# A change to a kernel

A Trainium2 kernel in raw Bass. Each change is traced through the code before it is run; then its result is given, and at the end why.

## The inputs

From the reference program:

~~~python
kernel_name = 'mk_xattn_ffn_d1_seqx_r8_f3c8b1'
~~~

The reference program's inputs, by name, type and shape:

~~~text
x: float32 [64, 64, 256]
ctx_2048: float32 [64, 64, 256]
L0_xattn_Wq: float32 [64, 64]
L0_xattn_bq: float32 [64]
L0_xattn_Wk: float32 [64, 64]
L0_xattn_bk: float32 [64]
L0_xattn_Wv: float32 [64, 64]
L0_xattn_bv: float32 [64]
L0_xattn_Wo: float32 [64, 64]
L0_xattn_bo: float32 [64]
L0_ffn_Wr: float32 [16, 256]
L0_ffn_bias: float32 [16]
L0_ffn_Wg: float32 [16, 256, 128]
L0_ffn_Wu: float32 [16, 256, 128]
L0_ffn_Wd: float32 [16, 128, 256]
L0_ffn_sWg: float32 [256, 128]
L0_ffn_sWu: float32 [256, 128]
L0_ffn_sWd: float32 [128, 256]
~~~

## The kernel

This version passes the check below. Parts that the changes do not touch are left out, as marked.

~~~python
import itertools
from contextlib import ExitStack
import concourse.bass as bass
from concourse import mybir
ALU = mybir.AluOpType
ACT = mybir.ActivationFunctionType
AX = mybir.AxisListType
F32 = mybir.dt.float32
BF16 = mybir.dt.bfloat16
I32 = mybir.dt.int32
class Step:
    def __init__(self, r, i=None, turn=4):
        self.r, self.i, self.turn = r, i, turn
    def batch(self, off=0):
        return self.r + off if self.i is None else self.turn * self.i + (self.r + off)
    def pair(self, off=0):
        h = (self.r + off) // 2
        return h if self.i is None else self.turn // 2 * self.i + h
    def mod(self, n, off=0):
        return (self.r + off) % n
    def odd_pair(self, off=0):
        return (self.r + off) // 2 % 2
    def value(self, per_batch, add):
        v = per_batch * self.r + add
        return v if self.i is None else (self.turn * per_batch) * self.i + v
    def pairs(self, off, per=1, add=0):
        v = per * ((self.r + off) // 2) + add
        return v if self.i is None else (self.turn // 2 * per) * self.i + v
    def turns(self, off, n, per, add=0):
        v = per * ((self.r + off) // n) + add
        return v if self.i is None else (self.turn // n * per) * self.i + v
    def has(self, off, n=64):
        return self.i is not None or 0 <= self.r + off < n
def wait(eng, sem, value, most=None):
    if isinstance(value, int):
        if most is not None:
            value = min(value, most)
        if value <= 0:
            return
    eng.wait_ge(sem, value)
def xattn_moe(nc, x, ctx_in, w6, bias6, rope, ident_in, w_router, b_router, w_gu, w_down,
              shared_gu, shared_down, counts, below, out):
    NB, C, T = 64, 64, 256
    P = 128
    H, D = 8, 8
    ORDER = (0, 2, 4, 6, 1, 3, 5, 7)
    NP = NB // 2
    PARTS = 3
    KR = PARTS * PARTS * D
    MROW = 96
    SCALE = float(D) ** -0.5
    EPS = 1e-5
    E, I = 16, 128
    TT = NP
# ... lines 55 to 75 left out
    def slots_for(g):
        return (2 * P * first_of(g + 1) + E * (P - 1)) // P
    LATE_COPY = 28
    PLACED = [(8 * g + 17, 6) for g in range(6)] + [(62, 6), (66, 1), (69, 2)]
# ... lines 80 to 86 stand in the diff
        def psum(name):
            return stack.enter_context(nc.psum_tensor(name, [P, 512], F32))
        def sem(name):
            return stack.enter_context(nc.semaphore(name))
# ... lines 91 to 98 stand in the diff
        ident_b = sb("ident_b", [P, P], BF16)
        eps = sb("eps", [P, 1])
        st1 = sb("st1", [P, 2, 6])
        mv1 = sb("mv1", [P, NP, 2])
        std1 = sb("std1", [P, NP])
        rstd1 = sb("rstd1", [P, NP])
        shift1 = sb("shift1", [P, NP])
        xn = sb("xn", [P, 2, T])
        work = sb("work", [P, 4, 2, T])
        rc, rs, qk, rest = [work[:, i] for i in range(4)]
        parts_sb = sb("parts_sb", [P, 2 * 2 * PARTS * T], BF16)
        parts = parts_sb[:].rearrange("p (n s k t) -> p n s k t", n=2, s=2, k=PARTS)
        QK = sb("QK", [P, 8, H, T], BF16)
        Q = [QK[:, i] for i in range(4)]
        K = [QK[:, 4 + i] for i in range(4)]
        M = sb("M", [P, 2, 2 * H])
        Mb = sb("Mb", [P, 2, 2, 2 * H], BF16)
        Mt = sb("Mt", [4 * H, 2, P], BF16)
        wide = sb("wide", [P, 8 * ROW])
        V = [wide[:, 1024 * i:1024 * i + 1024].rearrange("p (s b h e) -> p s b h e", s=2, b=2, h=H) for i in range(2)]
        Pr = [sb(f"Pr{i}", [P, 2 * T]) for i in range(H)]
        Vcols = [wide[:, 1024 * i:1024 * i + 1024] for i in range(2)]
        O = sb("O", [P, T])
        rden = sb("rden", [P, 16])
        On = [sb(f"On{i}", [P, 2, P]) for i in range(2)]
        OT = sb("OT", [P, T])
# ... lines 125 to 143 left out
        CU = sb("CU", [P, GROUPS + 1, W])
# ... lines 145 to 147 left out
        slot = sb("slot", [P, 2, TT], I32)
        small = sb("small", [P, 3, E])
        base, fill_at, ones = small[:, 0], small[:, 1].bitcast(I32), small[:, 2, 0:1]
# ... lines 151 to 166 left out
        ar = [OT[:, P * i:P * i + P] for i in range(2)]
# ... lines 168 to 172 left out
        bank_a = psum("bank_a")
        bank_b = psum("bank_b")
        tile_bank = (bank_a, bank_b)
        up_bank, mid_bank, down_bank = bank_st, (bank_o, bank_s[2]), bank_s[0:2]
        taken = [((n - 11) % 16 % 3, 1)[(n - 11) % 16 == 15] for n in range(2 * H)]
        S_BANK = (taken[:H], taken[H:])
        S_BACK = [[next(d for d in range(1, 9) if taken[H * m + k - d] == taken[H * m + k]) for k in range(H)]
                  for m in range(2)]
        s_x = [sem(f"s_xin{g}") for g in range(8)]
        s_w = sem("s_w")
        s_zero = sem("s_zero")
        s_pad = sem("s_pad")
        s_padc = sem("s_padc")
        s_wd = sem("s_wd")
        s_ck = [sem(f"s_ck{i}") for i in range(2)]
        s_cv = [sem(f"s_cv{i}") for i in range(2)]
        s_ptw = [sem(f"s_ptw{i}") for i in range(4)]
        s_stk = [sem(f"s_stk{i}") for i in range(4)]
        s_mr = [sem(f"s_mr{i}") for i in range(2)]
# ... lines 192 to 194 left out
        s_rstd1 = sem("s_rstd1")
        s_rc1 = sem("s_rc1")
        s_xn = sem("s_xn")
# ... lines 198 to 203 stand in the diff
        s_p2 = sem("s_p2")
        s_pt = sem("s_pt")
        s_S = sem("s_S")
# ... lines 207 to 221 left out
        s_WO = sem("s_WO")
# ... lines 223 to 227 left out
        s_bo = sem("s_bo")
# ... lines 229 to 249 left out
        s_const = sem("s_const")
# ... lines 251 to 278 left out
        def steps(eng, step, first=FIRST, loop=LOOP, last=LAST, turn=4):
            for b in range(first, loop[0] if loop else last):
                step(Step(b, None, turn))
            if not loop:
                return
            with eng.Fori(loop[0] // turn, loop[1] // turn) as i:
                for r in range(turn):
                    step(Step(r, i, turn))
            for b in range(loop[1], last):
                step(Step(b, None, turn))
# ... lines 289 to 291 left out
        PAD = 64
        MINUS = -1.0058441162109375
        Qf, Kf = [q.bitcast(F32) for q in Q], [k.bitcast(F32) for k in K]
# ... lines 295 to 311 left out
        def fill_rows(half, engine):
            _, rows = nc.values_load_multi_w_load_instructions(
                fill_at[0:1, E // 2 * half:E // 2 * (half + 1)], engines=[engine], min_val=0, max_val=BLANK - P,
                skip_runtime_bounds_check_because="a region's first row and a count of at most 4096")
            return rows
        def apart(eng):
            eng.wait_ge(s_w, 48)
        block = stack.enter_context(nc.Block())
        @block.sync
        def _(sp):
            def load_x(g):
                sp.dma_start(X[:, 4 * g:4 * g + 4, :],
# ... lines 324 to 334 stand in the diff
                if not isinstance(index, int):
                    sp.compute_val(index)
                return index
            def load(dst, sems, at, off, pair):
                p = at.odd_pair(off)
                sp.dma_start(dst[:, p:p + 1, :].rearrange("p a t -> p (a t)"),
                             ctx_in.rearrange("(n p) t -> n p t", p=P)[bass.ds(pair, 1), :, :]
                             .rearrange("n p t -> (n p) t")).then_inc(sems[p], 16)
            def weights(n):
# ... lines 344 to 350 left out
                if n == 2:
                    sp.wait_ge(s_blank, 2)
                    sp.dma_start(slots[BLANK:BLANK + P, :], blank).then_inc(s_fill, 16)
# ... lines 354 to 360 stand in the diff
                sp.wait_ge(s_ST, H * NB)
                for e in range(0, E, 4):
                    for c in range(2):
                        sp.dma_start(wgu[:, e:e + 4, c, :],
                                     w_gu.rearrange("e (c p) i -> p e c i", p=P)[:, e:e + 4, c, :]).then_inc(s_gu, 16)
            def step(at):
                if at.i is None and at.r == -7:
                    for g in range(1, 8):
                        load_x(g)
                if at.i is None and 0 <= at.r < 4:
                    weights(at.r)
                if at.i is None and at.r == 60:
                    late_weights()
                if at.i is None and at.r == DRAIN:
                    expert_weights()
                if at.r % 2 == 0 and at.has(8):
                    pair = known(at.pair(8))
                    alone(s_proj, at.value(1, 6))
                    load(ctx_k, s_ck, at, 8, pair)
                if at.r % 2 == 0 and at.has(4):
                    pair = known(at.pair(4))
                    alone(s_vp, at.pairs(4, add=-1))
# ... lines 383 to 403 stand in the diff
                    alone(s_tme, at.value(1, 2))
                    c = at.mod(4, 1)
                    m = at.mod(2, 1)
                    sp.dma_start(Q[c][MROW:MROW + 2].rearrange("r h t -> r (h t)"), Mt[:, m, :]).then_inc(s_mr[m], 16)
                if at.has(5):
# ... lines 409 to 421 stand in the diff
                sp.dma_start(slots[bass.ds(row, P), :], blank).then_inc(s_fill, 16)
            def feed(at):
                if at.has(0, NS):
                    read = known(at.value(1, -7))
                    row = early[at.r] if at.i is None and at.r < 8 else nc.values_load(first_row[0:1, bass.ds(at.batch(), 1)], engines=[mybir.EngineType.SP],
# ... lines 427 to 429 left out
                    sp.dma_start(xg[:, at.mod(8), :], slots[bass.ds(row, P), :]).then_inc(s_xg[at.mod(8)], 16)
# ... lines 431 to 437 left out
            sp.wait_ge(s_PV, 2 * NB)
# ... lines 439 to 472 left out
                sp.wait_ge(s_o[i], 16 * ((GROUPS - i + 1) // 2))
        @block.gpsimd
        def _(pool):
# ... lines 476 to 481 stand in the diff
            pool.wait_ge(s_zero, len(pieces))
            nc.gpsimd.memset(blank, 0.0).then_inc(s_blank, 1)
            pool.wait_ge(s_blank, 1)
            nc.gpsimd.iota(blank[:, T:T + 1].bitcast(mybir.dt.int32), pattern=[[0, 1]], base=2 * TT * P,
                           channel_multiplier=1).then_inc(s_blank, 1)
            pool.wait_ge(s_blank, 2)
            nc.gpsimd.memset(ring[:, :, T + 1:ROW], 0.0).then_inc(s_id, 1)
            nc.gpsimd.iota(tile_no[:, 0:1].bitcast(I32), pattern=[[0, 1]], base=0,
                           channel_multiplier=1).then_inc(s_const, 1)
            numbered = [1]
            def number(g, k):
                first = GROUP * g % RING
                if GROUP * g < LATE_COPY:
                    wait(pool, (s_second, s_first)[k], 16 * GROUP * (g - 2 if k == 0 else g + 1))
                else:
# ... lines 497 to 502 left out
            def scatter(g, k, first, end):
# ... lines 504 to 506 left out
                for n in range(first, end):
                    row = (n + GROUP * k if n >= LATE_COPY else n) % RING
                    pool.indirect_dma_start(
                        out=slots, out_offset=bass.IndirectOffsetOnAxis(ap=slot[:, k, n:n + 1], axis=0),
                        in_=ring[:, row, :], in_offset=None).then_inc((s_first, s_second)[k], 16)
            def step(at):
                if at.r % 2 == 0 and at.has(-4):
                    p = at.odd_pair(-4)
                    y, t = vv[:, p, 3:4], newton[:, 0:1]
                    if at.pair(-4) % GROUP == 0:
                        wait(pool, s_second, 16 * (at.pair(-4) - RING + GROUP))
# ... lines 518 to 520 left out
                    nc.gpsimd.tensor_tensor(t, mv2[:, p, 0:1], y, ALU.mult).then_inc(s_nw, 1)
                    wait(pool, s_nw, at.pairs(-4, 3, 2))
                    nc.gpsimd.tensor_tensor(vv[:, p, 0:1], newton[:, 2:3], t, ALU.subtract).then_inc(s_nw, 1)
# ... lines 524 to 528 left out
                if at.r in STORES and at.r < DRAIN:
                    nc.gpsimd.memset(stored, 0.0).then_inc(s_stored, 1)
                if at.has(6):
                    p, h = at.odd_pair(6), at.mod(2)
# ... lines 533 to 544 stand in the diff
                    wait(pool, s_TM, at.value(1, 1))
                    nc.gpsimd.tensor_tensor(Mb[:, c, 0, :], M[:, c, :], newton[:, 2:3].to_broadcast([P, 2 * H]),
                                            ALU.subtract).then_inc(s_hi, 1)
                    wait(pool, s_hi, at.value(1, 3))
                    nc.gpsimd.tensor_tensor(Mb[:, c, 1, :], M[:, c, :], Mb[:, c, 0, :],
# ... lines 550 to 556 stand in the diff
            for k in range(2):
                scatter(8, k, 30, 32)
            def put(at):
                if at.has(-4, NS):
                    wait(pool, s_ye, at.value(1, -3))
                    pool.indirect_dma_start(
                        out=results, out_offset=bass.IndirectOffsetOnAxis(
                            ap=ids_out[:, at.mod(8, -4):at.mod(8, -4) + 1], axis=0),
                        in_=ys[at.mod(8, -4)], in_offset=None,
                        bounds_check=2 * TT * P - 1, oob_is_err=False).then_inc(s_put[at.mod(8, -4)], 16)
# ... lines 567 to 572 stand in the diff
            def shared_silu(n):
                wait(act, s_sa, n - 1)
# ... lines 575 to 585 stand in the diff
                for k in range(H):
                    if at.has(0):
                        wait(act, s_ST, at.value(8, k + 1))
                        if k % 4 == 0:
                            wait(act, s_PV, at.value(2, -1 + k // 4))
                        nc.scalar.activation(Pr[k][:], bank_st[k % 2][:], ACT.Exp, scale=SCALE).then_inc(s_exp, 1)
                    if k == 1 and at.r % 2 == 0 and at.has(6):
                        p, pair = at.odd_pair(6), at.pair(6)
                        act.wait_ge(s_rstd1, 1 if at.i is None and pair < 4 else 2)
                        wait(act, s_proj, at.value(1, 3))
                        apart(act)
# ... lines 597 to 602 stand in the diff
                        wait(act, s_second, 16 * (at.pair(-4) // GROUP * GROUP - RING + GROUP))
                        apart(act)
                        nc.scalar.activation(ring[:, at.pair(-4) % RING, 0:T], X[:, bass.ds(at.pair(-4), 1), :].rearrange("p a t -> p (a t)"),
                                             ACT.Identity, scale=vv[:, p, 3:4], bias=vv[:, p, 0:1]).then_inc(s_xs, 1)
                    if k == 7 and at.r in (65, 66):
# ... lines 608 to 610 left out
                        nc.scalar.activation(ring[:, first + GROUP:first + GROUP + 2, 0:T],
                                             ring[:, first:first + 2, 0:T], ACT.Copy).then_inc(s_xc, 1)
                    if k == 2 and at.has(1):
                        m = at.mod(2, 1)
                        wait(act, s_TM, at.value(1, 2))
                        wait(act, s_mr[m], at.turns(1, 2, 16))
                        nc.scalar.activation(Mt[:, m, :], bank_a[:].bitcast(BF16)[0:4 * H, 0:P], ACT.Copy).then_inc(s_tme, 1)
                    if k == 2 and at.has(-1):
                        wait(act, s_PV, at.value(2, 0))
                        wait(act, s_T1, at.value(1, -1))
                        nc.scalar.activation(O[:], bank_o[:, 0:T], ACT.Copy).then_inc(s_Oe, 1)
                    if k == 0 and at.r % 2 == 1 and at.has(1):
                        wait(act, s_vp, at.pairs(1, add=1))
                        wait(act, s_PV, at.pairs(1, 4, -4))
                        nc.scalar.activation(
                            V[at.odd_pair(1)][:].rearrange("p s b h e -> p (s b h) e")[:, :, 0:D],
                            bank_a[:].rearrange("p (g e) -> p g e", e=D)[:, 0:32, :], ACT.Copy).then_inc(s_Ve, 1)
                    if k == 7 and at.r % 2 == 0 and at.has(-2):
                        wait(act, s_BT, at.pairs(-2, add=1))
                        wait(act, s_WO, at.pairs(-2))
                        nc.scalar.activation(OT[:], bank_b[:, 0:T], ACT.Copy).then_inc(s_BTe, 1)
                    if k == 0 and at.r % 2 == 0 and at.has(-6):
                        wait(act, s_xt, at.pairs(-6, add=1))
                        nc.scalar.activation(xT_all[:, at.pair(-6)], bank_b[:, 0:2 * P].rearrange("p (c n) -> p c n", c=2),
                                             ACT.Copy).then_inc(s_xte, 1)
# ... lines 636 to 641 left out
                    if (at.r, k) in ((69, 7), (70, 1)):
                        for row in fills[0:E // 4] if at.r == 69 else fills[E // 4:]:
                            act.dma_start(slots[bass.ds(row, P), :], blank).then_inc(s_fill, 16)
# ... lines 645 to 648 left out
            def tile(at, n, base):
                if at.has(0, n):
                    implied(act, at, s_g, at.value(1, base - 1))
                    wait(act, s_t, at.value(1, base + 1))
                    nc.scalar.activation(xTs[at.mod(2)][:], tile_bank[at.mod(2)][:, 0:2 * P]
                                         .rearrange("p (c n) -> p c n", c=2), ACT.Copy).then_inc(s_te, 1)
                if at.has(-3, n):
                    if at.i is None and at.r == 3:
# ... lines 657 to 659 left out
                    nc.scalar.activation(aT[at.mod(2, -3)][:, 0:P], mid_bank[at.mod(2, -3)][:, 0:P],
                                         ACT.Copy).then_inc(s_he, 1)
                if at.has(-1, n):
                    if at.i is None and at.r == 1:
# ... lines 664 to 666 left out
                    nc.scalar.activation(sg[:, at.mod(2, -1), 0:I], up_bank[at.mod(2, -1)][:, 0:I],
# ... lines 668 to 670 left out
            for n in range(EARLY, TT):
                shared_silu(n)
        @block.vector
        def _(dve):
# ... lines 675 to 681 stand in the diff
                    if p < end:
                        if p % 4 == 0 or p == first:
                            dve.wait_ge(s_x[p // 4], 16)
# ... lines 685 to 689 left out
            def scales(first, end):
# ... lines 691 to 693 left out
                nc.vector.scalar_tensor_tensor(shift1[:, first:end], mv1[:, first:end, 0], -1.0,
                                               rstd1[:, first:end], ALU.mult, ALU.mult).then_inc(s_rstd1, 1)
            stats(0, 4)
            dve.wait_ge(s_w, 48)
            nc.vector.tensor_copy(ident_b[:], ident[:]).then_inc(s_bo, 1)
            scales(0, 4)
            dve.wait_ge(s_bo, 2)
            nc.vector.tensor_tensor(beff[:], bank_a[:, 0:1], bias[:, 4:5], ALU.add).then_inc(s_beff, 1)
# ... lines 702 to 716 left out
            def constants():
# ... lines 718 to 724 left out
                nc.vector.tensor_scalar(base, cnt[:, 0:E], 1024.0, float(REGION), ALU.add, ALU.mult).then_inc(s_const, 1)
# ... lines 726 to 728 left out
            def route(g, n):
                first, size = first_of(g), SIZES[g]
                tiles, cols = slice(first, first + size), E * size
                cu, last = CU[:, g], n - 12 - size
# ... lines 733 to 755 left out
                if n >= 12 and last < 0:
                    j = n - 12
                    to = cu[:, E * j + E:E * j + 2 * E] if j < size - 1 else CU[:, g + 1, 0:E]
# ... lines 759 to 784 left out
            def shared_products(n, first, end):
                if first <= n - 1 < end:
# ... lines 787 to 789 left out
                    nc.vector.tensor_tensor(aT[j % 2][:, 0:P], sg[:, j % 2, 0:I], up_bank[j % 2][:, I:2 * I],
                                            ALU.mult).then_inc(s_sa, 1)
# ... lines 792 to 796 left out
            def tables(n):
# ... lines 798 to 803 left out
                if n == 1:
                    nc.vector.tensor_copy(fill_at, bank_a[:, 256 - E:256]).then_inc(s_fill_at, 1)
# ... lines 806 to 828 left out
                if n == 11:
                    op = nc.vector.scalar_tensor_tensor(tab_f[:, 1:2], tile_no[:, 1:2], float(P), tab_f[:, 1:2],
                                                        ALU.mult, ALU.add)
# ... lines 832 to 835 left out
            def variance(pair):
                wait(dve, s_mv2, pair + 1)
                nc.vector.tensor_scalar(vv[:, pair % 2, 0:1], mv2[:, pair % 2, 1:2], EPS, None, ALU.add).then_inc(s_guess, 1)
            rest_of_pairs = {-6: (4, 6), -5: (6, 14), -4: (14, 23), -3: (23, NP)}
            def step(at):
                for k in range(H):
# ... lines 842 to 845 left out
                    if at.has(2):
                        c = at.mod(2)
# ... lines 848 to 853 left out
                    if k == 2 and at.r % 2 == 1 and at.has(-3):
                        pair = at.pair(-3)
                        xp = X[:, bass.ds(pair, 1), :].rearrange("p a t -> p (a t)")
                        wait(dve, s_WO, at.pairs(-3, add=1))
                        nc.vector.scalar_tensor_tensor(xp, bank_b[:, 0:T], beff[:, 0:1], xp,
                                                       ALU.add, ALU.add).then_inc(s_x2, 1)
                    if k == 3 and at.r % 2 == 1 and at.has(-3):
                        nc.vector.bn_stats(st2[:], X[:, bass.ds(at.pair(-3), 1), :]
                                           .rearrange("p a t -> p (a t)")).then_inc(s_st2, 1)
                    if k == 4 and at.r % 2 == 1 and at.has(-3):
                        nc.vector.bn_aggr(mv2[:, at.odd_pair(-3), :], st2[:]).then_inc(s_mv2, 1)
                    if k == 0 and at.r % 2 == 0 and at.has(-4) and at.pair(-4) < NP - 1:
                        variance(at.pair(-4))
                    if (at.r, k) == (65, 5):
                        variance(NP - 1)
                    if k == 2 and at.r % 2 == 0 and at.has(-6):
                        if at.i is None and at.r == 6:
# ... lines 871 to 874 left out
                        nc.vector.tensor_tensor(LG[:, bass.ds(E * at.pair(-6), E)], bank_b[:, 0:E],
                                                br[:], ALU.add).then_inc(s_lge, 1)
                    if k == 4 and at.has(6):
# ... lines 878 to 886 stand in the diff
                        o = o.rearrange("p a j (g e) -> p a j g e", g=2)
                        wait(dve, s_T1, at.value(1, 0))
                        wait(dve, s_On, at.value(1, -1))
                        nc.vector.reciprocal(rden[:].rearrange("p (a j g) -> p a j g", a=2, g=2),
                                             o[:, :, :, :, D]).then_inc(s_rc, 1)
                        wait(dve, s_rc, at.value(1, 0))
                        half = at.mod(2, -1)
                        if half == 0:
                            wait(dve, s_BT, at.pairs(-1, add=-1))
                        nc.vector.tensor_tensor(
                            On[at.odd_pair(-1)][:, :, C * half:C * half + C]
                            .rearrange("p a (j g e) -> p a j g e", g=2, e=D), o[:, :, :, :, 0:D],
                            rden[:].rearrange("p (a j g o) -> p a j g o", a=2, g=2, o=1)
                            .to_broadcast([P, 2, H // 2, 2, D]),
                            ALU.mult).then_inc(s_On, 1)
# ... lines 902 to 908 left out
                    if (at.r, k) == (70, 6):
                        dve.wait_ge(s_tabt, 1)
                        nc.vector.tensor_copy(table[:], bank_a[0:1, 2 * P:4 * P].rearrange("p (a n) -> p a n", a=2)).then_inc(s_owner, 1)
                    if (at.r, k) == (71, 1):
                        dve.wait_ge(s_PV, 2 * NB)
                        dve.wait_ge(s_BT, NP)
                        nc.vector.tensor_tensor(prob[:, 1, :], m1[:, 1, :], m1[:, 0, :], ALU.subtract)
                        nc.vector.tensor_tensor(by_expert(Lm), by_expert(LG), over_experts(m1[:, 0, :]),
                                                ALU.subtract).then_inc(s_ex, 1)
                if at.i is None and at.r in rest_of_pairs:
                    stats(*rest_of_pairs[at.r])
                if at.i is None and at.r == 0:
                    scales(4, NP)
            steps(dve, step)
            def product(at, n, base):
                if at.has(-1, n):
                    implied(dve, at, s_h, at.value(1, base - 2))
                    wait(dve, s_si, at.value(1, base))
                    nc.vector.tensor_tensor(ar[at.mod(2, -1)][:], sg[:, at.mod(2, -1), 0:I],
                                            up_bank[at.mod(2, -1)][:, I:2 * I], ALU.mult).then_inc(s_a, 1)
            def slot_products(at):
                product(at, NS, 0)
                if at.has(-1, NS):
                    wait(dve, s_put[at.mod(8, -1)], at.turns(-1, 8, 16))
                    nc.vector.tensor_copy(ids_out[:, at.mod(8, -1):at.mod(8, -1) + 1],
                                          xg[:, at.mod(8, -1), T:T + 1].bitcast(I32)).then_inc(s_idc, 1)
                if at.has(-4, NS):
                    wait(dve, s_d, at.value(1, -3))
                    implied(dve, at, s_put[at.mod(8, -4)], at.turns(-4, 8, 16))
                    nc.vector.tensor_copy(ys[at.mod(8, -4)], down_bank[at.mod(2)][:, 0:T]).then_inc(s_ye, 1)
            def gates(n):
# ... lines 940 to 944 left out
                if n == 2:
                    then(nc.vector.tensor_tensor(prob[:, 1, :], prob[:, 0, :], prob[:, 3, :], ALU.mult))
# ... lines 947 to 950 left out
                if n == 5:
                    nc.vector.tensor_tensor(gate[:, 0, :], prob[:, 3, :], prob[:, 0, :], ALU.mult)
                    then(nc.vector.tensor_tensor(gate[:, 1, :], prob[:, 1, :], prob[:, 0, :], ALU.mult))
            def combine(g, j):
# ... lines 955 to 961 left out
                nc.vector.scalar_tensor_tensor(X[:, p, :], pair_in[:, g % 3, k, n, :], gate[:, k, p:p + 1], X[:, p, :],
                                               ALU.mult, ALU.add).then_inc((s_hs, s_comb)[k], 1)
# ... lines 964 to 978 left out
                shared_products(n, EARLY, TT)
            for g in range(7, GROUPS):
                for j in range(2 * SIZES[g]):
# ... lines 982 to 990 stand in the diff
                    wait(pe, sem_, value, most)
            def readers(at, bank):
                even = at.r % 2 == 0
                if bank is bank_a:
                    return ((s_tme, at.value(1, 1), NB), (s_On, at.value(1, -1), NB),
                            (s_Ve, at.pairs(0 if even else 1, add=1), NP))
                last, norm = (-4, -8) if even else (-3, -7)
                return ((s_rope, at.value(1, 6), NB), (s_BTe, at.pairs(last, add=1), NP),
                        (s_x2, at.pairs(-4 if even else -5, add=1), NP),
                        (s_xte, at.pairs(norm if even else -7, add=1), NP), (s_lge, at.pairs(norm, add=1), NP))
            def shared_matmuls(n, first, end):
                if first <= n < end:
                    wait(pe, s_sa, n - 1)
                    wait(pe, s_xte, n + 1)
                    for u in range(2):
                        for c in range(2):
                            last = nc.tensor.matmul(up_bank[n % 2][:, I * u:I * u + I], sgu[:, c, I * u:I * u + I],
                                                    xT_all[:, n, c, :], start=(c == 0), stop=(c == 1))
                    last.then_inc(s_sg, 1)
# ... lines 1010 to 1015 left out
            def values(at, group):
# ... lines 1017 to 1021 left out
                b = at.mod(2, off)
                for chunk in range(2):
                    for j in range(4):
                        first = 32 * (H * (2 * chunk + b) + 2 * j + group) - (D + 1) * group
                        last = nc.tensor.matmul(bank_o[32 * j:32 * j + 32, 0:T],
                                                Vcols[at.odd_pair(off)][:, first:first + 32],
                                                Pr[4 * group + j][:, T * chunk:T * chunk + T],
                                                start=(group == 0 and chunk == 0), stop=(group == 1 and chunk == 1))
                last.then_inc(s_PV, 1)
            def step(at):
                even = at.r % 2 == 0
                for k in range(H):
                    if at.has(2):
                        c = at.mod(4, 2)
                        if k == 0:
                            v = 32 * ((at.r + 2) // 4 + 1)
                            wait(pe, s_stk[c], v if at.i is None else 32 * at.i + v)
                        wait(pe, s_red, at.value(8, 16 + k + 1 - S_BACK[at.mod(2)][k]))
                        for t in range(2):
                            last = nc.tensor.matmul(bank_s[S_BANK[at.mod(2)][k]][:, T * t:T * t + T],
                                                    Q[c][0:KR, ORDER[k], P * t:P * t + P], K[c][0:KR, ORDER[k], :],
                                                    start=True, stop=True)
                        last.then_inc(s_S, 1)
                    if k == 4 and at.has(6):
                        p = at.odd_pair(6)
                        if even:
                            wait(pe, s_xn, at.pairs(6, add=1))
                            held(at, bank_b, (s_lge, at.pairs(-6, add=1), NP))
                        else:
# ... lines 1051 to 1060 stand in the diff
                            m = at.mod(2)
                            v = 16 * (at.r // 2 + 1)
                            wait(pe, s_mr[m], v if at.i is None else 32 * at.i + v)
                        wait(pe, s_exp, at.value(8, k - 1))
                        for s in range(2):
                            last = nc.tensor.matmul(bank_st[k % 2][:, T * s:T * s + T],
                                                    K[c][0:MROW + 2, ORDER[k], P * s:P * s + P],
                                                    Q[c][0:MROW + 2, ORDER[k], :], start=True, stop=True)
# ... lines 1069 to 1075 stand in the diff
                        held(at, bank_b, (s_xte, at.pairs(-6, add=1), NP))
                        for c in range(2):
                            last = nc.tensor.matmul(bank_b[:, 0:E], xT_all[:, at.pair(-6), c, :], wr[:, c, :],
                                                    start=(c == 0), stop=(c == 1))
                        last.then_inc(s_lg, 1)
                    if k == 2 and at.has(1):
# ... lines 1082 to 1084 left out
                        held(at, bank_a, (s_On, at.value(1, -1), NB) if even else (s_Ve, at.pairs(1, add=1), NP))
                        nc.tensor.transpose(bank_a[:].bitcast(BF16)[0:4 * H, 0:P],
                                            Mb[:, at.mod(2, 1)].rearrange("p a h -> p (a h)"),
# ... lines 1088 to 1090 left out
                    if k == 4 and at.has(-1):
                        wait(pe, s_Oe, at.value(1, 0))
                        held(at, bank_a, (s_tme, at.value(1, 2), NB))
                        if (at.r - 1, 6) in PLACED and not at.has(1):
                            wait(pe, s_rt, placed(PLACED.index((at.r - 1, 6)), 1) - 1)
                        for t in range(2):
                            last = nc.tensor.transpose(bank_a[:, P * t:P * t + P], O[:, P * t:P * t + P], ident[:])
                        last.then_inc(s_T1, 1)
                    if k == 6 and at.has(0):
                        values(at, 0)
                    if even and k == 6 and at.has(-2):
                        wait(pe, s_On, at.value(1, 0))
                        held(at, bank_b, (s_rope, at.value(1, 7), NB))
                        if at.i is None:
                            wait(pe, s_lge, at.pairs(-6, add=1))
                        for t in range(2):
                            last = nc.tensor.transpose(bank_b[:, P * t:P * t + P], On[at.odd_pair(-2)][:, t, :], ident[:])
                        last.then_inc(s_BT, 1)
                    if even and k == 7 and at.has(2):
                        p = at.odd_pair(2)
                        wait(pe, s_cv[p], at.turns(2, 4, 16, 16))
                        held(at, bank_a, (s_On, at.value(1, 0), NB))
                        if at.i is None:
# ... lines 1114 to 1120 stand in the diff
                        held(at, bank_b, (s_rope, at.value(1, 7), NB))
                        if at.i is None:
                            wait(pe, s_x2, at.pairs(-3, add=1), NP)
                        for c in range(2):
                            last = nc.tensor.transpose(bank_b[:, P * c:P * c + P],
                                                       ring[:, at.pair(-5) % RING, P * c:P * c + P], ident[:])
                        last.then_inc(s_xt, 1)
                    g = PLACED.index((at.r, k)) if (at.r, k) in PLACED else -1
                    if g >= 0:
                        cols = E * SIZES[g]
                        wait(pe, s_rt, ranked(g, 12 + SIZES[g]))
                        held(at, bank_a, (s_On, at.value(1, 0), NB))
                        nc.tensor.matmul(bank_a[:, 0:cols], low[:, 0, :], MM[:, 0:cols], start=True, stop=False)
                        nc.tensor.matmul(bank_a[:, 0:cols], low[:, 1, :], CU[:, g, 0:cols], start=False,
                                         stop=True).then_inc(s_pos, 1)
                        if g == GROUPS - 1:
                            nc.tensor.matmul(bank_a[:, 256 - NC:256], low[:, 1, :], CU[:, 1:GROUPS + 1, 0:E],
                                             start=True, stop=True).then_inc(s_carry, 1)
                    if (at.r, k) == (70, 5):
                        pe.wait_ge(s_tab, 13)
                        for c in range(2):
                            last = nc.tensor.matmul(bank_a[0:1, P * (2 + c):P * (3 + c)], tab_f[:, c:c + 1], ident[:],
                                                    start=True, stop=True)
                        last.then_inc(s_tabt, 1)
                    n = shared_tile(at, k)
                    if n == 0:
                        pe.wait_ge(s_late, 32)
                        pe.wait_ge(s_exp, H * NB)
                        pe.wait_ge(s_red, H * NB)
                    shared_matmuls(n, 0, EARLY)
            pe.wait_ge(s_bo, 2)
            pe.wait_ge(s_zero, 7)
            steps(pe, step)
            pe.wait_ge(s_owner, 1)
            def tile(at, n, base, load, gate_up, down):
                if at.has(0, n):
# ... lines 1157 to 1159 left out
                    for c in range(2):
                        last = nc.tensor.transpose(tile_bank[at.mod(2)][:, P * c:P * c + P],
                                                   rows_[:, P * c:P * c + P], ident[:])
                    last.then_inc(s_t, 1)
                if at.has(-1, n):
                    m = at.mod(2, -1)
                    implied(pe, at, s_te, at.value(1, base))
                    if at.i is None and at.r == 1:
# ... lines 1168 to 1170 left out
                    for c in range(2):
                        last = nc.tensor.matmul(up_bank[m][:, 0:2 * I], xTs[m][:, c, :], weights(c),
                                                start=(c == 0), stop=(c == 1))
                    last.then_inc(s_g, 1)
# ... lines 1175 to 1190 left out
            def slot_rows(at):
                wait(pe, s_xg[at.mod(8)], at.turns(0, 8, 16, 16))
# ... lines 1193 to 1216 left out
def kernel(**inputs):
# ... lines 1218 to 1220 left out
    H, D, T = 8, 8, 256
    x = np.ascontiguousarray(np.asarray(inputs["x"]).reshape(4096, T))
    ctx = np.ascontiguousarray(np.asarray(inputs["ctx_2048"]).reshape(4096, T))
    def by_channel(a, turn=0):
# ... lines 1225 to 1227 left out
    w6 = np.stack([by_channel(g["Wq"]).T, by_channel(g["Wq"], 4).T, by_channel(g["Wk"]).T,
# ... lines 1229 to 1234 left out
    one = np.stack([np.cos(ang), np.sin(ang) * sign], axis=1).astype(np.float32)
    rope = np.tile(np.repeat(one, H, axis=0), (2, 1, 1))
    arrays = {"x_dram": x, "ctx_dram": ctx, "w6": np.ascontiguousarray(w6),
              "bias6": np.ascontiguousarray(np.tile(b6, (2, 1))), "rope": np.ascontiguousarray(rope),
              "ident_dram": np.eye(128, dtype=np.float32)}
    m = {n: np.asarray(inputs["L0_ffn_" + n]) for n in ("Wr", "bias", "Wg", "Wu", "Wd", "sWg", "sWu", "sWd")}
    E, P = 16, 128
# ... lines 1242 to 1256 left out
~~~

## The check

Each version is built for the chip and then run in the instruction-level simulator with its race detector on. The run must end, and the outputs must be finite and agree with the reference within bounds. A version can fail by a data race, a semaphore race, a deadlock, NaN or inf, wrong values, a read of memory that it has not written, or a refusal by the build. The simulator fills memory that was never written with NaN and refuses most reads of bytes that still belong to an earlier tile.

## Change 1, to the kernel above

~~~diff
--- before.py
+++ after.py
@@ -80,7 +80,7 @@
     slots = nc.dram_tensor("slots", (BLANK + P, ROW), F32, kind="Internal").ap()
     results = nc.dram_tensor("results", (2 * TT * P, T), F32, kind="Internal").ap()
     SLOTS = PARTS + 2 * PARTS - 1
-    scratch = nc.dram_tensor("parts", (NB, SLOTS, C, T), BF16, kind="Internal").ap()
+    scratch = nc.dram_tensor("parts", (NP, SLOTS, P, T), BF16, kind="Internal").ap()
     with ExitStack() as stack:
         def sb(name, shape, dt=F32):
             return stack.enter_context(nc.sbuf_tensor(name, shape, dt))
@@ -91,8 +91,10 @@
         X = sb("X", [P, NP, T])
         ctx_kv = sb("ctx_kv", [P, 4, T])
         ctx_k, ctx_v = ctx_kv[:, 0:2], ctx_kv[:, 2:4]
-        w = sb("w", [P, 6, P])
+        w = sb("w", [P, 4, P])
         bias = sb("bias", [P, 6])
+        bias_qk = sb("bias_qk", [P, 4])
+        turned = sb("turned", [P, T])
         beff = sb("beff", [P, 1])
         tab = sb("tab", [P, 2, T])
         ident = sb("ident", [P, P])
@@ -198,6 +200,9 @@
         s_proj = sem("s_proj")
         s_vp = sem("s_vp")
         s_rope = sem("s_rope")
+        s_cos = sem("s_cos")
+        s_bias = sem("s_bias")
+        s_turn = sem("s_turn")
         s_qk = sem("s_qk")
         s_p1 = sem("s_p1")
         s_r1 = sem("s_r1")
@@ -324,11 +329,17 @@
                              x.rearrange("(n p) t -> p n t", p=P)[:, 4 * g:4 * g + 4, :]).then_inc(s_x[g], 16)
             load_x(0)
             sp.dma_start(bias[:], bias6).then_inc(s_w, 16)
-            sp.dma_start(tab[:], rope).then_inc(s_w, 16)
+            sp.dma_start(tab[:].rearrange("p a t -> p (a t)"),
+                         bass.AP(tensor=rope.tensor, offset=rope.offset,
+                                 ap=[[H * 2 * T, D], [0, 2 * H], [1, 2 * T]])).then_inc(s_w, 16)
             sp.dma_start(ident[:], ident_in).then_inc(s_w, 16)
             sp.wait_ge(s_zero, 1)
-            sp.dma_start(w[0:C, :, 0:C], w6).then_inc(s_wd, 16)
-            sp.dma_start(w[C:P, :, C:P], w6).then_inc(s_wd, 16)
+            for b in range(2):
+                rows = slice(C * b, C * b + C)
+                for n in range(2):
+                    sp.dma_start(w[rows, n].rearrange("p (d b h) -> p d b h", d=D, b=2)[:, :, b],
+                                 w6[:, 2 * n].rearrange("p (d h) -> p d h", d=D)).then_inc(s_wd, 16)
+                sp.dma_start(w[rows, 2:4, rows], w6[:, 4:6]).then_inc(s_wd, 16)
             def alone(sem_, value):
                 wait(sp, sem_, known(value))
             def known(index):
@@ -354,7 +365,7 @@
                 sp.dma_start(wd[:, e:e + 4, :], w_down[e:e + 4].rearrange("e p t -> p e t")).then_inc(s_wx, 16)
             def late_weights():
                 for n in range(4):
-                    sp.wait_ge(s_ptw[n], (32, 64)[n % 2] * NP // 2)
+                    sp.wait_ge(s_ptw[n], (16, 32)[n % 2] * NP // 2)
                 sp.dma_start(sgu, shared_gu.rearrange("(c p) i -> p c i", p=P)).then_inc(s_late, 16)
                 sp.dma_start(sd, shared_down).then_inc(s_late, 16)
             def expert_weights():
@@ -383,21 +394,22 @@
                     load(ctx_v, s_cv, at, 4, pair)
                 if at.i is None and at.r == -3:
                     sp.wait_ge(s_pad, 3)
-                    sp.wait_ge(s_padc, 6)
+                    sp.wait_ge(s_padc, 3)
+                    sp.wait_ge(s_zero, 10)
                 if at.has(3):
                     batch = known(at.batch(3))
                     c = at.mod(4, 3)
-                    q_written, k_written = known(at.turns(3, 4, 32, 32)), known(at.turns(3, 4, 64, 64))
+                    q_written, k_written = known(at.turns(3, 4, 16, 16)), known(at.turns(3, 4, 32, 32))
                     used = known(at.value(8, 0))
                     alone(s_ptw[2 * at.odd_pair(3)], q_written)
                     alone(s_ptw[2 * at.odd_pair(3) + 1], k_written)
                     alone(s_ST, used)
-                    src = scratch[bass.ds(batch, 1)].rearrange("a s c t -> (a s) (c t)")
-                    for dst, slot, turn in ((Q[c], 0, 0), (K[c], PARTS, C * T)):
-                        g = src[slot:slot + 1]
-                        rows = [[H * T, PARTS * D], [turn, PARTS], [1, H * T]]
+                    g = scratch[batch // 2]
+                    for dst, slot, turn in ((Q[c], 0, 0), (K[c], PARTS, P * T)):
+                        rows = [[2 * H * T, PARTS * D], [turn, PARTS], [1, H * T]]
                         sp.dma_start(dst[0:KR].rearrange("r h t -> r (h t)"),
-                                     bass.AP(tensor=g.tensor, offset=g.offset, ap=rows)).then_inc(s_stk[c], 16)
+                                     bass.AP(tensor=g.tensor, offset=g.offset + slot * P * T + batch % 2 * H * T,
+                                             ap=rows)).then_inc(s_stk[c], 16)
                 if at.has(1):
                     if at.r in STORES and at.r < DRAIN:
                         sp.wait_ge(s_stored, held_by_stores(at.r))
@@ -409,13 +421,11 @@
                     pair = known(at.pair(5))
                     alone(s_pt, at.value(1, 6))
                     n, qk_ = at.mod(4, 5), at.mod(2, 5)
-                    dst = scratch.rearrange("(n b) s c t -> n b c s t", b=2)
-                    for half in range(2):
-                        to = dst[bass.ds(pair, 1), half:half + 1].rearrange("n b c s t -> (n b c) s t")
-                        own = parts[C * half:C * half + C, at.odd_pair(5), qk_]
-                        sp.dma_start(to[:, PARTS * qk_:PARTS * qk_ + PARTS], own).then_inc(s_ptw[n], 16)
-                        if qk_:
-                            sp.dma_start(to[:, 2 * PARTS:SLOTS], own[:, 0:PARTS - 1, :]).then_inc(s_ptw[n], 16)
+                    to = scratch[pair].rearrange("s p t -> p s t")
+                    own = parts[:, at.odd_pair(5), qk_]
+                    sp.dma_start(to[:, PARTS * qk_:PARTS * qk_ + PARTS], own).then_inc(s_ptw[n], 16)
+                    if qk_:
+                        sp.dma_start(to[:, 2 * PARTS:SLOTS], own[:, 0:PARTS - 1, :]).then_inc(s_ptw[n], 16)
             steps(sp, step)
             sp.wait_ge(s_fill_at, 1)
             for row in fill_rows(0, mybir.EngineType.SP):
@@ -476,6 +486,7 @@
             pieces = [(w[:], 0.0)]
             for i in range(2):
                 pieces += [(V[i][:, :, :, :, 0:8], 0.0), (V[i][:, :, :, :, 9:32], 0.0), (V[i][:, :, :, :, 8:9], 1.0)]
+            pieces += [(Qf[i][PAD:P], 0.0) for i in range(1, 4)]
             for n, (piece, fill) in enumerate(pieces):
                 wait(pool, s_zero, n)
                 nc.gpsimd.memset(piece, fill).then_inc(s_zero, 1)
@@ -533,12 +544,10 @@
                     wait(pool, s_rope, at.value(1, 7))
                     wait(pool, s_pt, at.value(1, 5))
                     nc.gpsimd.tensor_tensor(qk[:, h], rc[:, h], rs[:, h], ALU.add).then_inc(s_qk, 1)
-                    wait(pool, s_ptw[at.mod(4, 6)], at.turns(6, 4, 64 if h else 32))
+                    wait(pool, s_ptw[at.mod(4, 6)], at.turns(6, 4, 32 if h else 16))
                     nc.gpsimd.tensor_tensor(parts[:, p, h, 0, :], rc[:, h], rs[:, h], ALU.add).then_inc(s_p1, 1)
                     wait(pool, s_p1, at.value(1, 7))
                     nc.gpsimd.tensor_tensor(rest[:, h], qk[:, h], parts[:, p, h, 0, :], ALU.subtract).then_inc(s_r1, 1)
-                    nc.gpsimd.tensor_tensor(parts[:, p, h, 1, :], qk[:, h], parts[:, p, h, 0, :],
-                                            ALU.subtract).then_inc(s_p2, 1)
                 if at.has(2):
                     c = at.mod(2)
                     wait(pool, s_red, at.value(8, 24))
@@ -550,7 +559,10 @@
                                             ALU.subtract).then_inc(s_msp, 1)
                 if at.has(6):
                     p, h = at.odd_pair(6), at.mod(2)
+                    nc.gpsimd.tensor_tensor(parts[:, p, h, 1, :], qk[:, h], parts[:, p, h, 0, :],
+                                            ALU.subtract).then_inc(s_p2, 1)
                     wait(pool, s_p2, at.value(1, 7))
+                    wait(pool, s_r1, at.value(1, 7))
                     nc.gpsimd.tensor_tensor(parts[:, p, h, 2, :], rest[:, h], parts[:, p, h, 1, :],
                                             ALU.subtract).then_inc(s_pt, 1)
             steps(pool, step)
@@ -567,6 +579,15 @@
             steps(pool, put, 0, None, NS + 4)
         @block.scalar
         def _(act):
+            for d in range(D):
+                rows = bias6[H * d:H * d + H]
+                act.dma_start(bias_qk[2 * H * d:2 * H * d + 2 * H],
+                              bass.AP(tensor=rows.tensor, offset=rows.offset, ap=[[C * 6, 2], [6, H], [1, 4]])).then_inc(s_bias, 16)
+            def copy_pad(i):
+                nc.scalar.activation(Kf[i][PAD:P], Kf[0][PAD:P], ACT.Copy).then_inc(s_padc, 1)
+            act.wait_ge(s_pad, 2)
+            for i in range(1, 3):
+                copy_pad(i)
             act.wait_ge(s_mv1, 4)
             nc.scalar.activation(std1[:, 0:4], mv1[:, 0:4, 1], ACT.Sqrt, bias=eps[:, 0:1]).then_inc(s_std1, 1)
             fills = []
@@ -575,11 +596,8 @@
                 wait(act, s_sg, n + 1)
                 nc.scalar.activation(sg[:, n % 2, 0:I], up_bank[n % 2][:, 0:I], ACT.Silu).then_inc(s_ssi, 1)
             def step(at):
-                if at.i is None and at.r == -5:
-                    act.wait_ge(s_pad, 3)
-                    for i in range(1, 4):
-                        nc.scalar.activation(Qf[i][PAD:P], Qf[0][PAD:P], ACT.Copy).then_inc(s_padc, 1)
-                        nc.scalar.activation(Kf[i][PAD:P], Kf[0][PAD:P], ACT.Copy).then_inc(s_padc, 1)
+                if at.r == -4:
+                    copy_pad(3)
                 if at.i is None and at.r == -2:
                     act.wait_ge(s_mv1, NP)
                     nc.scalar.activation(std1[:, 4:NP], mv1[:, 4:NP, 1], ACT.Sqrt, bias=eps[:, 0:1]).then_inc(s_std1, 1)
@@ -597,6 +615,12 @@
                         nc.scalar.activation(xn[:, p, :], X[:, bass.ds(pair, 1), :].rearrange("p a t -> p (a t)"),
                                              ACT.Identity, scale=rstd1[:, bass.ds(pair, 1)],
                                              bias=shift1[:, bass.ds(pair, 1)]).then_inc(s_xn, 1)
+                    if k == 4 and at.has(6):
+                        wait(act, s_cos, at.value(1, 7))
+                        wait(act, s_rope, at.value(1, 6))
+                        for half in range(2):
+                            nc.scalar.activation(turned[C * half:C * half + C], bank_b[C - C * half:P - C * half, 0:T],
+                                                 ACT.Copy).then_inc(s_turn, 1)
                     if k == 6 and at.r % 2 == 0 and at.has(-4):
                         p = at.odd_pair(-4)
                         wait(act, s_nw, at.pairs(-4, 3, 3))
@@ -675,7 +699,7 @@
             nc.vector.memset(eps[:], EPS)
             nc.vector.memset(newton[:, 1:2], -0.5)
             nc.vector.memset(newton[:, 2:3], 0.0)
-            for piece, fill in ((Qf[0][PAD:P], 0.0), (Kf[0][PAD:MROW], 0.0), (Kf[0][MROW:P], MINUS)):
+            for piece, fill in ((Kf[0][PAD:MROW], 0.0), (Kf[0][MROW:P], MINUS), (Qf[0][PAD:P], 0.0)):
                 nc.vector.memset(piece, fill).then_inc(s_pad, 1)
             def stats(first, end):
                 for p in range(first, end + 1):
@@ -878,9 +902,14 @@
                         h = at.mod(2)
                         wait(dve, s_proj, at.value(1, 7))
                         wait(dve, s_p1, at.value(1, 5))
-                        nc.vector.scalar_tensor_tensor(rc[:, h, :], bank_b[:, 0:T], bias[:, 2 * h:2 * h + 1],
-                                                       tab[:, 0, :], ALU.add, ALU.mult)
-                        nc.vector.scalar_tensor_tensor(rs[:, h, :], bank_b[:, T:2 * T], bias[:, 2 * h + 1:2 * h + 2],
+                        if at.r == -6:
+                            dve.wait_ge(s_bias, 16 * D)
+                        nc.vector.scalar_tensor_tensor(rc[:, h, :], bank_b[:, 0:T], bias_qk[:, 2 * h:2 * h + 1],
+                                                       tab[:, 0, :], ALU.add, ALU.mult).then_inc(s_cos, 1)
+                    if k == 5 and at.has(6):
+                        h = at.mod(2)
+                        wait(dve, s_turn, at.value(2, 14))
+                        nc.vector.scalar_tensor_tensor(rs[:, h, :], turned[:], bias_qk[:, 2 * h + 1:2 * h + 2],
                                                        tab[:, 1, :], ALU.add, ALU.mult).then_inc(s_rope, 1)
                     if k == 5 and at.has(-1):
                         o = bank_a[:, 0:T].rearrange("p (a j e) -> p a j e", a=2, e=32)[:, :, :, 0:2 * D + 2]
@@ -982,9 +1011,9 @@
                     combine(g, j)
         @block.tensor
         def _(pe):
-            pe.wait_ge(s_wd, 32)
+            pe.wait_ge(s_wd, 96)
             pe.wait_ge(s_w, 48)
-            nc.tensor.matmul(bank_a[:, 0:1], w[:, 5, :], bias[:, 5:6], start=True, stop=True).then_inc(s_bo, 1)
+            nc.tensor.matmul(bank_a[:, 0:1], w[:, 3, :], bias[:, 5:6], start=True, stop=True).then_inc(s_bo, 1)
             pe.wait_ge(s_beff, 1)
             def held(at, bank, main):
                 for sem_, value, most in ((main,) if at.i is not None else (main, *readers(at, bank))):
@@ -1051,10 +1080,8 @@
                             wait(pe, s_ck[p], at.turns(5, 4, 16, 16))
                             held(at, bank_b, (s_x2, at.pairs(-3, add=1), NP))
                         source = xn if even else ctx_k
-                        for r in range(2):
-                            last = nc.tensor.matmul(bank_b[:, T * r:T * r + T], w[:, r if even else 2 + r, :],
-                                                    source[:, p, :], start=True, stop=True)
-                        last.then_inc(s_proj, 1)
+                        nc.tensor.matmul(bank_b[:, 0:T], w[:, 0 if even else 1, :], source[:, p, :],
+                                         start=True, stop=True).then_inc(s_proj, 1)
                     if at.has(0):
                         c = at.mod(4)
                         if k == 0:
@@ -1069,7 +1096,7 @@
                         last.then_inc(s_ST, 1)
                     if not even and k == 1 and at.has(-3):
                         held(at, bank_b, (s_BTe, at.pairs(-3, add=1), NP))
-                        nc.tensor.matmul(bank_b[:, 0:T], w[:, 5, :], OT[:], start=True, stop=True).then_inc(s_WO, 1)
+                        nc.tensor.matmul(bank_b[:, 0:T], w[:, 3, :], OT[:], start=True, stop=True).then_inc(s_WO, 1)
                     if even and k == 2 and at.has(-6):
                         if at.i is None and at.r == 6:
                             pe.wait_ge(s_wr, 64)
@@ -1114,7 +1141,7 @@
                             wait(pe, s_tme, at.value(1, 2))
                         for s in range(2):
                             last = nc.tensor.matmul(bank_a[:, P * s:P * s + P], ctx_v[:, p, P * s:P * s + P],
-                                                    w[:, 4, :], start=True, stop=True)
+                                                    w[:, 2, :], start=True, stop=True)
                         last.then_inc(s_vp, 1)
                     if not even and k == 7 and at.has(-5):
                         wait(pe, s_xs, at.pairs(-5, add=1))
~~~

### Trace

1. The hunks in order.
- `scratch` becomes (32, 8, 128, 256), one block per pair.
- `w` shrinks to 4 planes; `bias_qk` and `turned` are new; so are `s_cos`, `s_bias`, `s_turn`.
- `tab` loads through a step-0 pattern; `w` loads in six DMAs, with q/k columns ordered (d b h).
- `s_ptw` totals halve; SP at r = -3 needs `s_padc` 3 and `s_zero` 10.
- The Q/K gather and the `parts` store follow the new `scratch`.
- Pool zeroes `Qf[1..3]`; the part-1 subtract moves down; `s_r1` is awaited.
- ACT loads `bias_qk`, copies K pads only, and swaps halves of `bank_b` into `turned`.
- The DVE memsets are reordered; rope splits over k = 4 and 5.
- PE needs `s_wd` 96, projects once, and uses planes 2 and 3.

2. Do the layouts agree? `np.repeat(one, H, axis=0)` puts channel (d, h) at row 8d + h. The new projection partition is 16d + 8b + h. The `tab` pattern steps 8 rows per d and repeats each row 16 times, giving 128 rows of 512. A DMA source may repeat, as the Trainium skill's "DMA: Bandwidth & Descriptors" states. `bias_qk` rows 16d..16d+15 take `bias6` rows 64b + 8d + h, columns 0..3; the last is row 127. Planes 0 and 1 come from `w6[:, 0]` (Wq) and `w6[:, 2]` (Wk), and the other batch's columns keep the memset zero, ordered by `sp.wait_ge(s_zero, 1)`. Planes 2 and 3 are old 4 and 5, matching the three PE renames.

3. Is the swap the rotation? A turn of 4 in d is 64 partitions: `turned[0:64]` reads `bank_b[64:128]` and `turned[64:128]` reads `bank_b[0:64]`. With D = 8 a turn of 4 is its own inverse, so direction cannot matter. The rotated bias is added from column 2h + 1, as before. The body of `by_channel` is left out. ScalarE may read PSUM and write SBUF; on input and output starting at different partitions the Trainium skill does not say, and both starts are quadrant boundaries. The DVE inputs `turned`, `bias_qk` and `tab` all start at partition 0.

4. Load counts. `s_wd`: 2 × 3 × 16 = 96, equal to PE's wait. `s_w` stays three DMAs, 48. `s_bias`: 8 × 16 = 128 = `16 * D`, awaited at r = -6, the first step with `has(6)`, before the first read of `bias_qk`.

5. `scratch` indices. `scratch[pair]`, `batch // 2` and `batch % 2` take plain integers if the steps are unrolled. `LOOP` is left out, but `at.pair(-4) % GROUP == 0` in a Python `if` and `PLACED` steps 17, 25, … only work unrolled. The d step is 16T and eight of them make one slot of 128T, so 24 rows span three slots. For K of batch 63 the end is 384T + 8T + 23·16T + 256T + 8T = 1024T, exactly the block size. Slots 0..2, 3..5 and 6..7 are all stored.

6. `s_ptw`. Index r + 5 adds 16 (q) or 32 (k) to semaphore (r + 5) % 4. Batch 0 at r = -3 needs 16 and 32, stored at r = -5 and -4. Batch 30 (pair 15, semaphores 2 and 3) needs 16·7 + 16 = 128 and 256, the eighth odd pair. Batch 63 needs 256 and 512, which are also the `late_weights` totals 16·32/2 and 32·32/2. Pool at index 4 needs 16, at index 5 needs 32. The next increments follow `alone(s_pt, …)` of that same index, so no later DMA can fill an earlier count.

7. Pads. `s_pad` 2 now means both `Kf[0]` memsets, the DVE queue being FIFO, and ACT awaits it before `copy_pad`. `s_padc` reaches 3 at r = -4. The gather writes rows 0..71, overlapping pad rows 64..71 and the rows `copy_pad` reads. SP holds it until `s_pad` 3 (`Qf[0]`), `s_padc` 3 and `s_zero` 10 (1 + 6 + 3 pieces). The `Mt` DMA into rows 96..97 is issued later on SP. The removed `act.wait_ge(s_pad, 3)` guarded reads of `Qf[0]`, which are gone, and of `Kf[0]`, which now stand behind `act.wait_ge(s_pad, 2)`. Does ACT reach r = -4 without SP's r = -3? Its earlier steps need projections 1 and 2, fed by `xn` and a `ctx_k` load issued earlier, so it does.

8. Can ACT's new read of `bank_b` collide? The Trainium skill's "PSUM — Partial Sum Buffer" warns that two engines reading one bank also collide. At r = -6 ACT needs `s_cos` 1, incremented on completion of the DVE read; at r = 57 it needs 64. The next PE writes all pass through `held`: the BT and xt transposes need `s_rope` r + 7, and `readers` adds `s_rope` r + 6 for the others, which is 1 for the projection at r = -5. `s_rope` now follows `wait(dve, s_turn, at.value(2, 14))`, which is 2 at r = -6 and 128 at r = 57, so it covers both ACT copies. Later DVE reads (`s_x2`, `s_lge`, next `s_cos`) each follow such a PE write.

9. `turned`, `rc`, `rs`. ACT overwrites `turned` after `s_rope` r + 6, the previous DVE read. The `rs` write at k = 5 stands behind `wait(dve, s_p1, at.value(1, 5))` at k = 4. Pool's `s_rope` r + 7 covers `rc` through `s_cos` → `s_turn` → `s_rope`.

10. Is there a cycle? ACT at k = 4 needs `s_cos`, which needs the projection (PE k = 4, behind `s_xn` from ACT k = 1 and `s_exp` up to k = 2), the S matmuls up to k = 4, and Pool's step r − 2. None needs ACT past k = 4. DVE at k = 5 needs ACT k = 4, whose Exp needs ST k = 4, issued right after the projection. PE at k = 6 then gets `s_rope`. The DVE's routing waits are left out; the printed ones form no cycle.

11. Pool's moved subtract. It reads `qk` and part 0 after `wait(pool, s_p1, …7)`, which followed both writes, and all operands use the same partitions. It overwrites part 1 after the `s_ptw` wait earlier in the step. Part 2 awaits `s_p2` and `s_r1` at r + 7, each incremented once per step. `qk` and `rest` are rewritten two steps on, behind `s_pt` r + 5.

12. Space. `w` gives back 1024 bytes per partition, `turned` takes 1024, `bias_qk` 16; three semaphores are added.

13. Weighing. Counts, bounds and layouts all matched, and no fault followed from the printed lines. The riskiest new access is ACT's read of `bank_b`, closed by `wait(act, s_cos, at.value(1, 7))` before it and by `s_turn` feeding `s_rope` after it. The remaining doubt lies in the builder's handling of the hand-built DMA patterns and of the partition-shifted copy. The version is expected to pass.

Verdict before the run: it passes the check (chance of passing: 82 in 100).

### Result

The version passed the check. It also gave the right result on a Trainium2 chip.

## Why change 1 passed

A near version failed with a data race:

~~~text
RaceCondition: Serialization hazard (Pool instruction with Q7 core 4 writing SBUF partitions 64-79 then Pool instruction with Q7 core 0 writing SBUF partitions 64-79): the earlier instruction is Pool instruction #16 and engine Pool is only synchronized with Pool instructions through #14 when the current instruction issues; two Q7 cores both reading, or both writing, the same 16 SBUF partitions at the same time can corrupt data and hang the Pool engine (seen on trn2 hardware). Make the Pool engine wait for the earlier instruction's completion before it issues the current one.
Earlier instruction:
[cut]
~~~

From that version to this one:

~~~diff
--- before.py
+++ after.py
@@ -186,5 +186,4 @@
         s_pad = sem("s_pad")
         s_padc = sem("s_padc")
-        s_padq = sem("s_padq")
         s_wd = sem("s_wd")
         s_ck = [sem(f"s_ck{i}") for i in range(2)]
@@ -397,5 +396,5 @@
                     sp.wait_ge(s_pad, 3)
                     sp.wait_ge(s_padc, 3)
-                    sp.wait_ge(s_padq, 3)
+                    sp.wait_ge(s_zero, 10)
                 if at.has(3):
                     batch = known(at.batch(3))
@@ -488,4 +487,5 @@
             for i in range(2):
                 pieces += [(V[i][:, :, :, :, 0:8], 0.0), (V[i][:, :, :, :, 9:32], 0.0), (V[i][:, :, :, :, 8:9], 1.0)]
+            pieces += [(Qf[i][PAD:P], 0.0) for i in range(1, 4)]
             for n, (piece, fill) in enumerate(pieces):
                 wait(pool, s_zero, n)
@@ -500,6 +500,4 @@
             nc.gpsimd.iota(tile_no[:, 0:1].bitcast(I32), pattern=[[0, 1]], base=0,
                            channel_multiplier=1).then_inc(s_const, 1)
-            for i in range(1, 4):
-                nc.gpsimd.memset(Qf[i][PAD:P], 0.0).then_inc(s_padq, 1)
             numbered = [1]
             def number(g, k):
~~~

The fragile place was the new zeroing of `Qf[1..3][PAD:P]` on Pool. These memsets start at partition 64 (`PAD = 64`). In the near version they stood after the `tile_no` iota, each incrementing `s_padq`, with no Pool wait between them and that iota or the `ring` memset before it.

The message states the deciding rule: two Q7 cores writing the same 16 partitions at once can corrupt data and hang Pool, so Pool must wait for the earlier instruction's completion. It reports core 4 and then core 0 on partitions 64-79. The pair is cut; likely a full-height write (the iota or the `ring` memset), then the first pad memset.

The Trainium skill's "GPSIMD Engine Reference" agrees that consecutive Pool instructions do not order the cores. On trn2 this has been seen to corrupt data and hang the engine, as the message says; the near version was not run on a chip.

This version appends the pads to `pieces`. `wait(pool, s_zero, n)` makes each memset wait for all earlier pieces, and `pool.wait_ge(s_zero, len(pieces))` (10) holds back the `blank` memset and everything after it. `sp.wait_ge(s_zero, 10)` replaces the `s_padq` wait before the gather that overwrites rows 64..71.

The trace in hindsight. The forecast was right, but by reasons that miss the shown risk. Step 7 counted `s_zero` to 10 for SP's gather only. It never checked the pad memsets against their Pool neighbours, and never quoted `wait(pool, s_zero, n)`, the line that decides. Step 13 ranked ACT's read of `bank_b` riskiest instead.

One detail of step 10 is false, without effect on its conclusion: the projection at PE k = 4 stands behind `s_exp` only up to k = 1, because the wait `at.value(8, k - 1)` that reaches the exp of k = 2 belongs to ST k = 4, which is issued after the projection.

Step 3 rested on the left-out `by_channel`, step 5 inferred unrolling with `LOOP` left out, and step 10 left the DVE routing waits unseen. The build and the correct chip result settle the hand-built DMA patterns and the partition-shifted ACT copy.

To carry over. When a change adds a Pool instruction whose operand starts at a partition other than 0, check that Pool has a completion wait or an explicit drain between it and the Pool instructions in which a different Q7 core writes the same 16 partitions that it writes, or reads the same 16 partitions that it reads, both before and after it.
